# A change to a kernel

A Trainium2 kernel in raw Bass. Each change is traced through the code before it is run; then its result is given, and at the end why.

## The reference

~~~python
import numpy as np
import jax
import jax.numpy as jnp
def _softmax(x, axis=-1):
    return jax.nn.softmax(x, axis=axis)
def _gelu(x):
    return jax.nn.gelu(x, approximate=True)
def _silu(x):
    return jax.nn.silu(x)
def _sigmoid(x):
    return jax.nn.sigmoid(x)
def _layernorm(x, axis=-1, eps=1e-05):
    m = jnp.mean(x, axis=axis, keepdims=True)
    v = jnp.var(x, axis=axis, keepdims=True)
    return (x - m) / jnp.sqrt(v + eps)
def _scatter_add(tgt, idx, src, axis=0):
    return tgt.at[idx].add(src)
def _segment_sum(src, seg, n):
    return jax.ops.segment_sum(src, seg, n)
kernel_name = 'mk_adj_ffn_d1_adj_r2_06478b'
def setup_inputs(seed: int=0):
    np.random.seed(seed)
    _w = jnp.asarray
    def _rec_inputs():
        import jax
        import jax.numpy as jnp
        _gk = jax.random.key(seed)
        x = -0.0002928 + 1 * jax.random.normal(jax.random.fold_in(_gk, 1), (16, 512, 256), jnp.float32)
        _a = jax.random.bernoulli(jax.random.fold_in(_gk, 2), 0.03125, (16, 512, 512))
        _a = jnp.logical_or(_a, jnp.swapaxes(_a, -1, -2))
        _a = jnp.logical_or(_a, jnp.eye(512, dtype=bool))
        adj = _a.astype(jnp.int32)
        return (x, adj)
    x, adj = _rec_inputs()
    def _L0_gnn_setup():
        import jax, jax.numpy as jnp
        import numpy as np
        B, N, H, NH = (8, 512, 256, 8)
        DK = H // NH
        key = jax.random.key(seed)
        ks = jax.random.split(key, 6)
        x = jax.random.normal(ks[0], (B, N, H), dtype=jnp.float32)
        adj = jax.random.randint(ks[1], (B, N, N), 0, 2, dtype=jnp.int32)
        adj = jnp.maximum(adj, jnp.eye(N, dtype=jnp.int32)[None])
        s = 1.0 / np.sqrt(H)
        Wq = jax.random.normal(ks[2], (H, H), dtype=jnp.float32) * s
        Wk = jax.random.normal(ks[3], (H, H), dtype=jnp.float32) * s
        Wv = jax.random.normal(ks[4], (H, H), dtype=jnp.float32) * s
        Wg = jax.random.normal(ks[5], (H, 2 * H), dtype=jnp.float32) * (1.0 / np.sqrt(2 * H))
        bg = jnp.zeros((H,), dtype=jnp.float32)
        return {'x': x, 'adj': adj, 'Wq': Wq, 'Wk': Wk, 'Wv': Wv, 'Wg': Wg, 'bg': bg}
    _L0_gnn_all = _L0_gnn_setup()
    _L0_gnn_in = {k: v for k, v in _L0_gnn_all.items() if k in ('Wq', 'Wk', 'Wv', 'Wg', 'bg')}
    del _L0_gnn_all
    def _L0_ffn_setup():
        import jax, jax.numpy as jnp
        import numpy as np
        B, T, H = (2, 1024, 256)
        E, K, INTER = (8, 2, 512)
        key = jax.random.key(seed)
        ks = jax.random.split(key, 8)
        s_h = 1.0 / np.sqrt(H)
        s_i = 1.0 / np.sqrt(INTER)
        return {'x': jax.random.normal(ks[0], (B, T, H), dtype=jnp.float32), 'router_w': jax.random.normal(ks[1], (H, E), dtype=jnp.float32) * s_h, 'Wg': jax.random.normal(ks[2], (E, H, INTER), dtype=jnp.float32) * s_h, 'Wu': jax.random.normal(ks[3], (E, H, INTER), dtype=jnp.float32) * s_h, 'Wd': jax.random.normal(ks[4], (E, INTER, H), dtype=jnp.float32) * s_i, 'Sg': jax.random.normal(ks[5], (H, INTER), dtype=jnp.float32) * s_h, 'Su': jax.random.normal(ks[6], (H, INTER), dtype=jnp.float32) * s_h, 'Sd': jax.random.normal(ks[7], (INTER, H), dtype=jnp.float32) * s_i}
    _L0_ffn_all = _L0_ffn_setup()
    _L0_ffn_in = {k: v for k, v in _L0_ffn_all.items() if k in ('router_w', 'Wg', 'Wu', 'Wd', 'Sg', 'Su', 'Sd')}
    del _L0_ffn_all
    return {'x': x, 'adj': adj, 'L0_gnn_Wq': _L0_gnn_in['Wq'], 'L0_gnn_Wk': _L0_gnn_in['Wk'], 'L0_gnn_Wv': _L0_gnn_in['Wv'], 'L0_gnn_Wg': _L0_gnn_in['Wg'], 'L0_gnn_bg': _L0_gnn_in['bg'], 'L0_ffn_router_w': _L0_ffn_in['router_w'], 'L0_ffn_Wg': _L0_ffn_in['Wg'], 'L0_ffn_Wu': _L0_ffn_in['Wu'], 'L0_ffn_Wd': _L0_ffn_in['Wd'], 'L0_ffn_Sg': _L0_ffn_in['Sg'], 'L0_ffn_Su': _L0_ffn_in['Su'], 'L0_ffn_Sd': _L0_ffn_in['Sd']}
def reference(x, adj, L0_gnn_Wq, L0_gnn_Wk, L0_gnn_Wv, L0_gnn_Wg, L0_gnn_bg, L0_ffn_router_w, L0_ffn_Wg, L0_ffn_Wu, L0_ffn_Wd, L0_ffn_Sg, L0_ffn_Su, L0_ffn_Sd):
    import jax
    import jax.numpy as jnp
    def _L0_gnn_ref(x, adj, Wq, Wk, Wv, Wg, bg):
        import jax, jax.numpy as jnp
        import numpy as np
        B, N, H, NH = (8, 512, 256, 8)
        DK = H // NH
        b, n, h = x.shape
        q = (x @ Wq.T).reshape(b, n, NH, DK)
        k = (x @ Wk.T).reshape(b, n, NH, DK)
        v = (x @ Wv.T).reshape(b, n, NH, DK)
        scores = jnp.einsum('bqhd,bkhd->bhqk', q, k) / jnp.sqrt(jnp.float32(DK))
        mask = (adj != 0)[:, None, :, :]
        scores = jnp.where(mask, scores, -jnp.inf)
        attn = jax.nn.softmax(scores, axis=-1)
        c = jnp.einsum('bhqk,bkhd->bqhd', attn, v).reshape(b, n, h)
        gate = jax.nn.sigmoid(jnp.concatenate([c, x], axis=2) @ Wg.T + bg)
        return gate * x + (1.0 - gate) * c
    def _L0_ffn_ref(x, router_w, Wg, Wu, Wd, Sg, Su, Sd):
        import jax, jax.numpy as jnp
        import numpy as np
        B, T, H = (2, 1024, 256)
        E, K, INTER = (8, 2, 512)
        b, t, h = x.shape
        flat = x.reshape(b * t, h)
        n = flat.shape[0]
        full_scores = jax.nn.softmax(flat @ router_w, axis=-1)
        w, idx = jax.lax.top_k(full_scores, K)
        w = w / jnp.sum(w, axis=-1, keepdims=True)
        cw = jnp.zeros((n, E), dtype=flat.dtype).at[jnp.arange(n)[:, None], idx].add(w)
        g = jnp.einsum('nh,ehi->eni', flat, Wg)
        u = jnp.einsum('nh,ehi->eni', flat, Wu)
        y = jnp.einsum('eni,eih->enh', jax.nn.silu(g) * u, Wd)
        out = jnp.einsum('ne,enh->nh', cw, y)
        out = out + jax.nn.silu(flat @ Sg) * (flat @ Su) @ Sd
        return out.reshape(b, t, h)
    x = x + _L0_gnn_ref(_layernorm(x, axis=-1), adj, L0_gnn_Wq, L0_gnn_Wk, L0_gnn_Wv, L0_gnn_Wg, L0_gnn_bg)
    x = x + _L0_ffn_ref(_layernorm(x, axis=-1), L0_ffn_router_w, L0_ffn_Wg, L0_ffn_Wu, L0_ffn_Wd, L0_ffn_Sg, L0_ffn_Su, L0_ffn_Sd)
    return x
_drawn_inputs = setup_inputs
def setup_inputs(seed=0):
    import zlib
    import numpy as np
    out = dict(_drawn_inputs(seed))
    spreads = {'L0_gnn_bg': (0.0, 0.27)}
    factors = {}
    for name, (base, spread) in spreads.items():
        noise = np.random.default_rng([zlib.crc32(name.encode()), seed]).standard_normal(out[name].shape)
        drawn = base * np.exp(spread * noise) if base else spread * noise
        out[name] = jnp.asarray(drawn.astype(out[name].dtype))
    for name, factor in factors.items():
        out[name] = (out[name] * factor).astype(out[name].dtype)
    return out
~~~

## The kernel

This version passes the check below. Parts that the changes do not touch are left out, as marked.

~~~python
from collections import namedtuple
from contextlib import ExitStack
import concourse.bass as bass
from concourse import mybir
P = 128
F32 = mybir.dt.float32
F32R = mybir.dt.float32r
# ... lines 8 to 13 stand in the diff
LN_EPS = 1e-5
MASKED = -1e30
BLOCK = 512
XW = 256 + 4
UNIT_AT = {"L0": 0, "M0": 1, "Q1": 2, "K1": 4, "V0": 6, "V1": 8, "C0": 10, "C1": 11, "R0": 12, "Z0": 14, "Z1": 15, "Z2": 16,
           "Z3": 17, "P0": 18, "P1": 19, "Q0": 22, "K0": 24, "X0": 29, "X1": 30}
HALVES = "QKV"
ACT_AT = {"exp": 5}
DVE_AT = {"choose": 3, "mark": 4, "weigh": 6, "place": 14, "stat": 12, "var": 12, "bias0": 4, "bias1": 16, "gate": (17, 19),
          "x1": (18, 20), "stat2": (19, 21), "var2": 23}
# ... lines 24 to 37 left out
def seam(nb, slots, count, slot, step, prepare=None):
# ... lines 39 to 47 left out
    for n in range(count):
        for q in range(4):
            step(n, q)
            if 4 * n + q < len(groups):
# ... lines 52 to 58 stand in the diff
    DK = D // NH
    KF = D // P
    HPT = P // DK
    SCALE = float(DK) ** -0.5
# ... lines 63 to 68 left out
    RING = 8
    GRP = 4
    TB_ = 2 * GRP
    HALF = 2 * P
    POS = NH * NT
    if True:
        def sb(name, shape, dt=F32):
            return held.enter_context(nc.sbuf_tensor(name, shape, dt))
        def sem(name):
            return sems.enter_context(nc.semaphore(name))
        S = banks[0:2]
        T = banks[2:4]
        C = banks[4]
# ... lines 82 to 100 left out
        ct = [sb(f"ct{i}", [P, N]) for i in range(2)]
        nmax = sb("nmax", [P, RING])
# ... lines 103 to 105 left out
        ct_h = sb("ct_h", [P, KF, N], F32R)
        ct_l = sb("ct_l", [P, KF, N], F32R)
        z = sb("z", [P, NT, D])
        diff = sb("diff", [P, NT, D])
        x1 = sb("x1", [P, NT, D])
        W0, W1, WE, WT = D, D + 1, D + 2, D + 3
        wg_h = sb("wg_h", [P, 2 * KF, D], F32R)
        wg_l = sb("wg_l", [P, 2 * KF, D], F32R)
        bgt = sb("bgt", [P, D])
        bgh = sb("bgh", [P, D], F32R)
        bg2 = sb("bg2", [P, D], F32R)
        pick2 = sb("pick2", [P, P], F32R)
        rw = sb("rw", [P, KF, E])
        rw_wide = sb("rw_wide", [P, KF, DK])
# ... lines 120 to 125 left out
        tok_i = sb("tok_i", [P, NT], I32)
# ... lines 127 to 132 left out
        mv2 = sb("mv2", [P, NT, 2])
# ... lines 134 to 136 left out
        rstd2 = sb("rstd2", [P, NT])
# ... lines 138 to 141 left out
        ef = sb("ef", [P, NT, 2])
# ... lines 143 to 160 left out
        g_full = sem("g_full")
# ... lines 162 to 178 left out
        s_xn2 = sem("s_xn2")
        s_st = sem("s_st")
        s_rt = sem("s_rt")
        s_el = sem("s_el")
        s_rt0 = sem("s_rt0")
# ... lines 184 to 189 stand in the diff
        RT_EF = RT_IX + 1
        RT_OH = RT_EF + 1
# ... lines 192 to 218 left out
        def has(b, name, att, pre, post):
            kind = name[0]
# ... lines 221 to 224 left out
        def unit(b, name):
            return (b + 1) * NU + ORDER.index(name)
# ... lines 227 to 234 left out
        def behind(b, p, lag, att):
            if p >= lag:
                return b, p - lag, att
            before = att if not isinstance(b, int) else 0 < b <= NB
# ... lines 239 to 241 left out
        def pieces(b, p):
            if b == NB and p == UNIT_AT["R0"]:
                return [u for u in PIECES[p] if u[0] != "R0"]
            if b == NB and p == SEAM_RANKS:
                return [("R0", 0, True)] + PIECES[p]
            return PIECES[p]
        def f32(t):
            return t.bitcast(F32)
        def first(b):
            return isinstance(b, int) and b == -1
        def send_head(eng, r, part=range(3)):
            m, j = r // HPT, r % HPT
            for rows in part:
# ... lines 255 to 340 left out
        def tensor(pe):
# ... lines 342 to 346 left out
            def turn(out, src, kf):
                for i in range(NT):
                    last = pe.transpose(out[:, P * i:P * i + P], src[:, i, P * kf:P * kf + P], ident[:, :])
                return last
            def do_unit(b, par, name, piece, end):
# ... lines 352 to 366 left out
                if name[0] == "P":
                    pe.wait_ge(s_xn, B * NT + NT)
                    last = turn(o, xn, k)
                elif name[0] in "QK":
# ... lines 371 to 374 left out
                    xs = s if k == 0 else 1 - s
                    c0 = (D if name[0] == "K" else 0) + P * k
                    last = split(o[:, :], wqkv_h[:, piece, c0:c0 + P], wqkv_l[:, piece, c0:c0 + P],
                                 xt_h[xs][:, piece, :], xt_l[xs][:, piece, :], piece == 0, piece == KF - 1)
                elif name[0] == "V":
                    i = 2 * k + piece
                    for kf in range(KF):
                        last = split(o[:, D * piece:D * piece + D], xt_h[1 - s][:, kf, P * i:P * i + P],
                                     xt_l[1 - s][:, kf, P * i:P * i + P], wqkv_h[:, kf, 2 * D:],
                                     wqkv_l[:, kf, 2 * D:], kf == 0, kf == KF - 1)
                elif name[0] == "C":
                    pe.wait_ge(s_norm, A * 2 + 2)
                    last = turn(o, c_tok, k)
                elif name[0] == "Z":
# ... lines 389 to 395 left out
                    for kf in range(KF):
                        pe.wait_ge(g_free, unit(b, f"C{kf}") + 1)
                        last = split(o[:, 0:D], ct_h[:, kf, tok], ct_l[:, kf, tok],
                                     wg_h[:, kf, :], wg_l[:, kf, :], False, kf == KF - 1)
                elif name[0] == "X":
                    pe.wait_ge(s_xn2, A * NT + NT)
                    last = turn(o, xn2, k)
# ... lines 403 to 412 left out
                elif name[0] == "R":
# ... lines 414 to 419 left out
                    last = pe.matmul(oe, ones_b[:, :], msum[:, :].rearrange("p (o e) -> p o e", o=1)
# ... lines 421 to 423 left out
            def at(b, p):
# ... lines 425 to 436 left out
                if was:
# ... lines 438 to 441 left out
                    for kt in range(NT):
                        last = pe.transpose(T[ep % 2][:, P * kt:P * kt + P],
# ... lines 444 to 452 left out
                if was and ep % TB_ == 0:
# ... lines 454 to 459 left out
                    for kt in range(NT):
                        for j in range(GRP):
                            last = pe.matmul(C[DK * j:DK * j + DK, HALF * r:HALF * r + HALF],
# ... lines 463 to 466 left out
                if was and ep % 16 == 0:
                    g = ep // 16
                    pe.wait_ge(s_ct, eb * 2 + g + 1)
                    for i in range(NT):
                        last = pe.transpose(C[:, P * i:P * i + P], ct[g][:, P * i:P * i + P], ident[:, :])
# ... lines 472 to 560 left out
        def vector(dve):
# ... lines 562 to 567 left out
            def split_qkv():
                dve.wait_ge(s_set, 3)
                dve.tensor_tensor(wqkv_l[:, 0, :], zf[:, 0:3 * D], f32(wqkv_h[:, 0, :]), ALU.subtract).then_inc(s_lo, 1)
                dve.tensor_tensor(wqkv_l[:, 1, :], df[:, 0:3 * D], f32(wqkv_h[:, 1, :]), ALU.subtract).then_inc(s_lo, 1)
# ... lines 572 to 578 stand in the diff
                dve.tensor_copy(bgh[:, :], bgt[:, :]).then_inc(s_set, 1)
                dve.wait_ge(s_pick, 2)
                dve.tensor_copy(rw_wide[:, :, 0:E], rw[:, :, :]).then_inc(s_pick, 1)
                dve.wait_ge(s_set, 5)
                dve.tensor_tensor(wg_l[:, :, :], x1[:, :, :], f32(wg_h[:, :, :]), ALU.subtract).then_inc(s_lo, 1)
                dve.tensor_tensor(bg2[:, :], bgt[:, :], f32(bgh[:, :]), ALU.subtract).then_inc(s_lo, 1)
# ... lines 585 to 682 left out
            def mark(A):
# ... lines 684 to 686 left out
                dve.tensor_tensor(oh, ef[:, :, :].rearrange("p i (k o) -> p (i k) o", o=1)
                                  .to_broadcast([P, 2 * NT, E]),
                                  iota_e[:, :].rearrange("p (o e) -> p o e", o=1)
                                  .to_broadcast([P, 2 * NT, E]), ALU.is_equal).then_inc(s_rt, 1)
                dve.wait_ge(s_rt, rt + RT_OH)
                ohk = oh.rearrange("p (i k) e -> p i k e", k=2)
                dve.tensor_tensor(mb[:, :, :], ohk[:, :, 0, :], ohk[:, :, 1, :], ALU.add).then_inc(s_rt, 1)
                dve.tensor_tensor(dl[:, :], mx8[:, :, 1], mx8[:, :, 0], ALU.subtract).then_inc(s_rt, 1)
                dve.wait_ge(s_rt, rt + RT_MB)
                dve.tensor_reduce(msd[:, :], mb[:, :, :].rearrange("p i e -> p e i"), AX_X,
# ... lines 697 to 711 stand in the diff
                dve.wait_ge(g_full, unit(b, "R0") + 1)
                low(b, par, "R0")
                dve.tensor_tensor(msum[:, :], msum[:, :], msd[:, :], ALU.add).then_inc(s_rt, 1)
                dve.wait_ge(g_free, unit(b, "R0") + 1)
                oh = onehot[:, :, :].rearrange("p (i k) e -> p i k e", k=2)
                dve.tensor_tensor(pick[:, :, :, :], oh, posb[:, :, :].rearrange("p i (o e) -> p i o e", o=1)
                                  .to_broadcast([P, NT, 2, E]), ALU.mult).then_inc(s_rt, 1)
                dve.wait_ge(s_rt, rt + RT_PICK)
# ... lines 720 to 798 left out
        def pool(pool):
# ... lines 800 to 805 left out
            for m in (ident, ident_b):
                pool.affine_select(out=m[:, :], in_=m[:, :], compare_op=ALU.not_equal, fill=1.0, base=0,
                                   pattern=[[-1, P]], channel_multiplier=1).then_inc(s_const, 1)
            pool.affine_select(out=below[:, :], in_=below[:, :], compare_op=ALU.is_gt, fill=0.0, base=0,
                               pattern=[[1, P]], channel_multiplier=-1).then_inc(s_const, 1)
# ... lines 811 to 824 stand in the diff
                if p in SCATTER_AT and 2 <= b <= NB:
                    if att:
                        pool.wait_ge(s_full, b * POS + p)
                        pool.nop().then_inc(s_held_pool, 1)
# ... lines 829 to 839 left out
                if post and p in (POOL_AT["diff"], POOL_AT["x1"]):
                    pool.wait_ge(s_norm, A * 2 + 2)
                    pool.wait_ge(s_xp, A * 32 + 32)
                    if p == POOL_AT["diff"]:
                        pool.wait_ge(s_mix, A * 4)
                        pool.tensor_tensor(diff[:, :, :], xnp[:, :, :], c_tok[:, :, :],
                                           ALU.subtract).then_inc(s_d, 1)
                    else:
                        pool.wait_ge(s_st, A * 32)
                        pool.wait_ge(s_xn2, A * NT)
                        pool.tensor_tensor(x1[:, :, :], xp[:, :, :], c_tok[:, :, :],
                                           ALU.add).then_inc(s_d, 1)
                if post and p == POOL_AT["rstd2"]:
                    pool.wait_ge(s_stat2, A * (2 * NT + 1) + 2 * NT + 1)
# ... lines 854 to 864 stand in the diff
def ffn_phase(nc, sems, held, banks, att, w_dram, xt2_dram, x1_dram, xg_dram, out, ident, msum, s_scat, nb, slots,
              region, experts, inter):
    D = out.shape[1]
    TOKENS = nb * BLOCK
    KF = D // P
    MT = inter // P
    NT = BLOCK // P
    SH = nb
    HB = BLOCK // 2
# ... lines 874 to 884 left out
    assert SH % 2 == 0 and NR % 2 == 1 and NT % 2 == 0
    MAXB = TOKENS // BLOCK
    def is_half(r):
        return r in (5, 11, 16, 22, 27, 33) or r == NR - 1
    def tiles(n):
        return NT // 2 if n >= SH and is_half(n - SH) else NT
    def place_of(r):
        halves = sum(is_half(q) for q in range(r))
        return halves if is_half(r) else r - halves
# ... lines 894 to 900 stand in the diff
            return held.enter_context(nc.sbuf_tensor(name, shape, dt))
        def sem(name):
            return sems.enter_context(nc.semaphore(name))
        GB, UB, TB, OB = banks[0:2], banks[2:4], banks[4:6], banks[6:8]
        raw1 = sb("raw1", [P, WC])
        wh1, wl1 = (sb(name, [P, WC], F32R) for name in ("wh1", "wl1"))
        xh0, xl0 = (sb(name, [P, KF, BLOCK], F32R) for name in ("xh0", "xl0"))
        xb0 = sb("xb0", [P, NT, XW])
        xb1 = sb("xb1", [P, NT, XW])
# ... lines 910 to 916 left out
        xh, xl, xb, ah, al = [xh0, xh1], [xl0, xl1], [xb0, xb1], [ah0, ah1], [al0, al1]
        fones = sb("fones", [P, P], BF16)
        pad = sb("pad", [P, NT, XW])
        padi = sb("padi", [P, NT], I32)
# ... lines 921 to 929 left out
        ef = sb("eft", [P, experts])
# ... lines 931 to 961 left out
        htab_e = sb("htab_e", [P, NHALF], I32)
        htab_r = sb("htab_r", [P, NHALF], I32)
        tstart = sb("tstart", [P, experts])
        ends = sb("ends", [P, experts], I32)
        own = sb("own", [P, 1])
        wa = sb("wa", [P, NT])
        wb = sb("wb", [P, NT])
# ... lines 969 to 974 stand in the diff
        s_ones = sem("s_ones")
        s_k = sem("s_k")
        s_cnt = sem("s_cnt")
        s_tb = sem("s_tb")
        s_th = sem("s_th")
        s_pad = sem("s_pad")
        s_tail = sem("s_tail")
# ... lines 982 to 994 stand in the diff
        u_full = sem("u_full")
# ... lines 996 to 1001 left out
        s_held_dve, s_held_pool, s_held_sp = (sem(f"f_held_{e}") for e in ("dve", "pool", "sp"))
# ... lines 1003 to 1010 left out
        def flat(s):
            return xb[s][:, :, :].rearrange("p i w -> p (i w)")[:, 0:KF * BLOCK]
# ... lines 1013 to 1016 left out
        def pool(pool, scatter):
# ... lines 1018 to 1027 left out
            def add(n, s, first):
# ... lines 1029 to 1045 left out
        def sync(sp):
# ... lines 1047 to 1054 left out
            def load_weights(n, s):
                r = n - SH
                c = place_of(r)
                e = sp.value_load((htab_e if is_half(r) else tab_e)[0:1, c:c + 1], min_val=0, max_val=experts - 1)
                sp.dma_start(raw[s][:, :], w_dram[bass.ds(e, 1)].rearrange("o p c -> p (o c)")).then_inc(s_raw[s], 16)
            def load_routed(n, s):
                r, tl = n - SH, tiles(n)
# ... lines 1062 to 1069 stand in the diff
                for part in range(3):
                    c = slice(CH * part, CH * part + CH)
# ... lines 1072 to 1082 left out
            def load_expert(n):
                s = n % 2
                if n == SH - 1:
                    sp.wait_ge(s_tb, TB_N)
# ... lines 1087 to 1096 stand in the diff
                    sp.wait_ge(s_scat, nb * 2 * NT * 16)
                    sp.wait_ge(s_tail, experts * 16)
                    sp.wait_ge(s_pad, 32)
                load_routed(n + 1, 1 - s)
            def body(n):
                s, shared, before, after = flags(n)
                if before is None:
                    return
                if n + 1 == SH - 2:
                    sp.wait_ge(att.s_st, nb * 32)
                if after:
                    sp.wait_ge(x_lo, n * KF)
                    sp.nop().then_inc(s_held_sp, 1)
                    load_shared(n + 1, 1 - s)
                if SH - 2 <= n <= NBLK - 3:
                    load_expert(n + 1)
                if n == HALF_TABLES:
                    sp.wait_ge(s_tb, TB_N)
                    sp.dma_start(out[TOKENS:TOKENS + BLOCK].rearrange("(q p) d -> p q d", p=P),
                                 pad[:, :, 0:D]).then_inc(s_pad, 16)
                    sp.dma_start(xg_dram[UNUSED:UNUSED + BLOCK].rearrange("(q p) d -> p q d", p=P),
                                 pad[:, :, :]).then_inc(s_pad, 16)
                if HALF_TABLES <= n < HALF_TABLES + experts // 2:
                    for e in range(2 * (n - HALF_TABLES), 2 * (n - HALF_TABLES) + 2):
                        row = sp.value_load(ends[0:1, e:e + 1], min_val=0, max_val=(experts - 1) * region + TOKENS)
                        sp.dma_start(xg_dram[bass.ds(row, BLOCK)].rearrange("(p q) d -> p q d", q=NT),
                                     pad[:, :, :]).then_inc(s_tail, 16)
                if before:
                    for j in range(2):
                        sp.wait_ge(s_y[j], n)
                    sp.dma_start(run_of(out, n - 1), yb[1 - s][:, :, :]).then_inc(s_yb[1 - s], 16)
                    if after:
                        load_x1(n + 1, 1 - s)
            def end():
                for t in range(2):
# ... lines 1132 to 1147 stand in the diff
                return pe.matmul(out_, ll, rh, start=False, stop=last)
            def gate_up(n, s, m, shared):
                ws = wslot(s, shared)
                cols = P * tiles(n)
                if m == 0:
                    pe.wait_ge(x_lo, n * 2 + 2)
# ... lines 1154 to 1157 left out
                for w, (bank, free, full) in enumerate([(GB, s_sg, g_full), (UB, s_am, u_full)]):
# ... lines 1159 to 1162 left out
                    for k in range(KF):
                        c = CH * w + inter * k + P * m
                        last = split(bank[m % 2][:, 0:cols], wh[ws][:, c:c + P], wl[ws][:, c:c + P],
                                     xh[s][:, k, 0:cols], xl[s][:, k, 0:cols], k == 0, k == KF - 1)
                    last.then_inc(full, 1)
            def down(n, s, shared):
# ... lines 1169 to 1171 left out
                for j in range(2):
# ... lines 1173 to 1176 left out
                    for ii in range(tiles(n) // 2):
                        i = tiles(n) // 2 * j + ii
                        for m in range(MT):
                            c = 2 * CH + D * m
                            last = split(OB[j][:, D * ii:D * ii + D], ah[s][:, m, P * i:P * i + P],
                                         al[s][:, m, P * i:P * i + P], wh[ws][:, c:c + D], wl[ws][:, c:c + D],
                                         m == 0, m == MT - 1)
                    last.then_inc(y_full, 1)
            def count_tokens():
                pe.wait_ge(s_ones, 1)
                pe.wait_ge(att.s_rt, nb * att.RT)
                pe.wait_ge(att.g_free, att.unit(nb + 1, "R0") + 1)
                pe.matmul(TB[0][:, 0:experts], fones[:, :], msum[:, :], start=True, stop=True).then_inc(s_cnt, 1)
            def quarter(n, q):
                s, shared, before, after = flags(n)
                if n == COUNT and q == 0:
# ... lines 1193 to 1217 stand in the diff
                if first:
                    act.wait_ge(s_yb[s], SH // 2 * 16)
                else:
                    act.wait_ge(s_acc, acc(n - 1 - SH))
                for j in range(2):
                    act.wait_ge(y_full, n * 2 + j + 1)
                    for ii in range(tiles(n) // 2):
                        i = tiles(n) // 2 * j + ii
                        last = act.activation(yb[s][:, i, :], OB[j][:, D * ii:D * ii + D], ACT.Copy,
                                              scale=wt[n % RING][:, i:i + 1])
                    last.then_inc(s_y[j], 1)
            def silu(n, s, m):
                k0 = n * MT + m
                cols = P * tiles(n)
                act.wait_ge(g_full, k0 + 1)
                if not (isinstance(k0, int) and k0 < 2):
                    act.wait_ge(s_am, k0 - 1)
                act.activation(sg[m % 2][:, 0:cols], GB[m % 2][:, 0:cols], ACT.Silu).then_inc(s_sg, 1)
                act.wait_ge(s_am, k0 + 1)
                act.activation(ah[s][:, m, 0:cols], am[m % 2][:, 0:cols], ACT.Copy).then_inc(s_ah, 1)
            def prepare(p):
                if p == FIRST_HIGH:
                    high(0, 0, True)
            def quarter(n, q):
# ... lines 1242 to 1247 stand in the diff
                        out_(n - 1, 1 - s, n <= SH + 2)
                if n == NBLK - 1 and q == MT - 1:
                    out_(n, s, False)
            return prepare, quarter
        def vector(dve):
            step = [0]
            def chain(ins):
                step[0] += 1
                ins.then_inc(s_tb, 1)
# ... lines 1257 to 1262 left out
            def low(s, part, before):
                dve.wait_ge(s_wh, before + part + 1)
                c = slice(CH * part, CH * part + CH)
                dve.tensor_tensor(wl[s][:, c], raw[s][:, c], f32(wh[s][:, c]), ALU.subtract).then_inc(s_wl, 1)
            def high_routed(n, s, part):
                dve.wait_ge(s_raw[s], (n - SH - s) * 8 + 16)
                if not (isinstance(n, int) and n == SH):
                    if part < 2:
                        dve.wait_ge(u_full, (n - 1) * MT)
                    else:
                        dve.wait_ge(y_full, (n - 1) * 2)
# ... lines 1274 to 1285 stand in the diff
                dve.wait_ge(s_sg, k0 + 1)
                if not (isinstance(k0, int) and k0 < 2):
                    dve.wait_ge(s_al, k0 - 1)
                cols = P * tiles(n)
                dve.tensor_tensor(am[m % 2][:, 0:cols], sg[m % 2][:, 0:cols], UB[m % 2][:, 0:cols],
                                  ALU.mult).then_inc(s_am, 1)
                dve.wait_ge(s_ah, k0 + 1)
                dve.tensor_tensor(al[s][:, m, 0:cols], am[m % 2][:, 0:cols], f32(ah[s][:, m, 0:cols]),
                                  ALU.subtract).then_inc(s_al, 1)
            def out_shared(n, s):
                dve.wait_ge(s_x1b[s], (n - s) * 8 + 16)
                if not isinstance(n, int) or n >= 2:
                    dve.wait_ge(s_yb[s], (n - s) * 8)
                for j in range(2):
                    dve.wait_ge(y_full, n * 2 + j + 1)
                    dve.tensor_tensor(yb[s][:, 2 * j:2 * j + 2, :], OB[j][:, :].rearrange("p (i d) -> p i d", d=D),
                                      x1b[s][:, 2 * j:2 * j + 2, :], ALU.add).then_inc(s_y[j], 1)
            def take(n, s):
# ... lines 1304 to 1322 stand in the diff
                dve.memset(pad[:, :, :], 0.0).then_inc(s_k, 1)
                dve.memset(px[:, :], 0.0).then_inc(s_k, 1)
                dve.memset(pr[:, :], float(UNUSED)).then_inc(s_k, 1)
                dve.wait_ge(s_k, K0)
                dve.tensor_copy(kf_[:, :], ki[:, :]).then_inc(s_k, 1)
                dve.tensor_scalar(kh_[:, :], ki[:, :], float(HB), None, ALU.add).then_inc(s_k, 1)
                dve.tensor_copy(sf[:, :], si[:, :]).then_inc(s_k, 1)
# ... lines 1330 to 1336 stand in the diff
                dve.tensor_scalar(jr[:, :], jf[:, :], float(BLOCK), None, ALU.mult).then_inc(s_k, 1)
                dve.wait_ge(s_k, K1 + 2)
                dve.wait_ge(s_cnt, 1)
                chain(dve.tensor_copy(cnt[:, :], TB[0][:, 0:experts]))
                def count_over(limits, result):
                    chain(dve.tensor_tensor(cmp[:, :, :], over(cnt[:, :], [P, experts, MAXB], "p (e o) -> p e o"),
                                            over(limits[:, :], [P, experts, MAXB], "p (o k) -> p o k"), ALU.is_gt))
                    chain(dve.tensor_reduce(result[:, :], cmp[:, :, :], AX_X, ALU.add))
# ... lines 1345 to 1413 left out
            def prepare(p):
                if p in SHARED_AT:
                    part = SHARED_AT[p]
                    if part == 0:
                        dve.wait_ge(att.g_full, att.unit(nb - 1, "V1") + 1)
                        dve.wait_ge(att.s_xnst, nb * 16)
                    dve.wait_ge(s_raws[part], 16)
# ... lines 1421 to 1427 stand in the diff
                    dve.wait_ge(att.t_full, nb * slots)
                if q == 0 and after is False:
# ... lines 1430 to 1433 left out
                if q == 1:
# ... lines 1435 to 1440 left out
                        tables()
# ... lines 1442 to 1448 stand in the diff
                        low_routed(n + 1, 1 - s, 2)
# ... lines 1450 to 1453 left out
def f32(t):
    return t.bitcast(F32)
def program(nc, x, adj, wqkv, wgate, bg, router_w, w_all, out):
    nb, n, d = x.shape
    experts = router_w.shape[1]
    inter = w_all.shape[2] * P // (3 * d)
    tokens = nb * n
    region = tokens + BLOCK
    assert XW == d + 4 and n == BLOCK
    xn_dram = nc.dram_tensor("xn_dram", (tokens, d), F32, kind="Internal").ap()
    x1_dram = nc.dram_tensor("x1_dram", (tokens, d), F32, kind="Internal").ap()
    xt2_dram = nc.dram_tensor("xt2_dram", (nb, P, n * d // P), F32, kind="Internal").ap()
    xg_dram = nc.dram_tensor("xg_dram", (experts * region + BLOCK, XW), F32, kind="Internal").ap()
    with ExitStack() as ctx:
        def sb(name, shape, dt=F32):
# ... lines 1469 to 1482 stand in the diff
            block = held.enter_context(nc.Block())
# ... lines 1484 to 1553 left out
~~~

## The check

Each version is built for the chip and then run in the instruction-level simulator with its race detector on. The run must end, and the outputs must be finite and agree with the reference within bounds. A version can fail by a data race, a semaphore race, a deadlock, NaN or inf, wrong values, a read of memory that it has not written, or a refusal by the build. The simulator fills memory that was never written with NaN and refuses most reads of bytes that still belong to an earlier tile.

## Change 1, to the kernel above

~~~diff
--- before.py
+++ after.py
@@ -8,6 +8,7 @@
 BF16 = mybir.dt.bfloat16
 I32 = mybir.dt.int32
 U32 = mybir.dt.uint32
+U16 = mybir.dt.uint16
 ALU = mybir.AluOpType
 ACT = mybir.ActivationFunctionType
 AX_X = mybir.AxisListType.X
@@ -52,7 +53,7 @@
                 for b, p in groups[4 * n + q]:
                     slot(b, p)
 def attention_phase(nc, sems, held, banks, x, adj, wqkv, wgate, bg, router_w, xn_dram, x1_dram, xt2_dram, xg_dram,
-                    ident, msum, xn2, idx, s_scat, region):
+                    ident, msum, xn2, xs, idx, s_scat, region):
     NB, N, D = x.shape
     NT = N // P
     NH = 8
@@ -184,6 +185,7 @@
         s_lo = sem("s_lo")
         s_half = sem("s_half")
         s_pick = sem("s_pick")
+        s_halves = sem("s_halves")
         s_held_pe, s_held_dve, s_held_pool, s_held_sp = (sem(f"s_held_{e}") for e in ("pe", "dve", "pool", "sp"))
         RT_MAX = NT
         RT_IX = RT_MAX + NT
@@ -572,7 +574,7 @@
             def prepare():
                 dve.memset(msum[:, :], 0.0).then_inc(s_rt0, 1)
                 dve.wait_ge(s_const, 9)
-                dve.tensor_scalar(xn2[:, :, WT], tok_i[:, :], -float(N), None, ALU.add).then_inc(s_rt0, 1)
+                dve.tensor_scalar(xs[:, :, WT], tok_i[:, :], -float(N), None, ALU.add).then_inc(s_rt0, 1)
                 dve.tensor_copy(iota_e[:, :], iota_i[:, :]).then_inc(s_rt0, 1)
                 dve.wait_ge(s_rt0, 3)
                 dve.tensor_scalar(start_e[:, :], iota_e[:, :], float(region), None, ALU.mult).then_inc(s_rt0, 1)
@@ -697,15 +699,15 @@
                                   ALU.add).then_inc(s_rt, 1)
             def weigh(A):
                 rt = A * RT
-                wv = xn2[:, :, W0:W1 + 1]
+                wv = xs[:, :, W0:W1 + 1]
                 dve.wait_ge(s_el, A + 1)
                 dve.wait_ge(s_scat, A * 16 * 2 * NT)
                 dve.tensor_scalar(ea[:, :], el[:, :], 1.0, None, ALU.add).then_inc(s_rt, 1)
                 dve.wait_ge(s_rt, rt + RT_EA)
                 dve.reciprocal(wv[:, :, 0], ea[:, :]).then_inc(s_rt, 1)
                 dve.wait_ge(s_rt, rt + RT_W0)
-                dve.tensor_copy(xn2[:, :, WE], ef[:, :, 0]).then_inc(s_rt, 1)
-                dve.tensor_scalar(xn2[:, :, WT], xn2[:, :, WT], float(N), None, ALU.add).then_inc(s_rt, 1)
+                dve.tensor_copy(xs[:, :, WE], ef[:, :, 0]).then_inc(s_rt, 1)
+                dve.tensor_scalar(xs[:, :, WT], xs[:, :, WT], float(N), None, ALU.add).then_inc(s_rt, 1)
                 dve.tensor_tensor(wv[:, :, 1], el[:, :], wv[:, :, 0], ALU.mult).then_inc(s_rt, 1)
             def place(b, par):
                 rt = (b - 2) * RT
@@ -811,14 +813,17 @@
             pool.iota(iota_i[:, :], [[1, E]], base=0, channel_multiplier=0).then_inc(s_const, 1)
             pool.iota(tok_i[:, :], [[P, NT]], base=0, channel_multiplier=1).then_inc(s_const, 1)
             pool.wait_ge(s_half, 1)
+            xs_half = xs[:, :, :].bitcast(U16)
+            xn2_half = xn2[:, :, :].bitcast(U16).rearrange("p i (d h) -> p i d h", h=2)
             def scatter(A, j):
                 if j == 0:
                     pool.wait_ge(s_rt, A * RT + RT_IDX)
                     pool.nop().then_inc(s_held_pool, 1)
+                    pool.wait_ge(s_halves, A * 2 + 2)
                 i, k = j // 2, j % 2
                 pool.indirect_dma_start(
                     out=xg_dram, out_offset=bass.IndirectOffsetOnAxis(ap=idx[:, i, k:k + 1], axis=0),
-                    in_=xn2[:, i, :], in_offset=None).then_inc(s_scat, 16)
+                    in_=xs[:, i, :], in_offset=None).then_inc(s_scat, 16)
             def at(b, p):
                 par, att, pre, post = flags(b)
                 B, A = b + 1, b - 1
@@ -854,11 +859,18 @@
                     pool.tensor_tensor(rstd2[:, :], vr2[:, :], mhalf[:, :], ALU.pow).then_inc(s_rstd2, 1)
                 if post and p == POOL_AT["xn2"]:
                     pool.wait_ge(s_rstd2, A + 1)
+                    if A > 0:
+                        pool.wait_ge(g_full, unit(b - 1, "X1") + 1)
+                        pool.nop().then_inc(s_held_pool, 1)
+                        pool.wait_ge(s_halves, A * 2)
+                    for i in range(NT):
+                        pool.tensor_scalar(xn2[:, i, :], x1[:, i, :], mv2[:, i, 0:1], rstd2[:, i:i + 1],
+                                           ALU.subtract, ALU.mult).then_inc(s_xn2, 1)
                     pool.wait_ge(s_scat, A * 16 * 2 * NT)
                     pool.nop().then_inc(s_held_pool, 1)
-                    for i in range(NT):
-                        pool.tensor_scalar(xn2[:, i, 0:D], x1[:, i, :], mv2[:, i, 0:1], rstd2[:, i:i + 1],
-                                           ALU.subtract, ALU.mult).then_inc(s_xn2, 1)
+                    pool.wait_ge(s_xn2, A * NT + NT)
+                    for h in range(2):
+                        pool.tensor_copy(xs_half[:, :, D * h:D * h + D], xn2_half[:, :, :, 1 - h]).then_inc(s_halves, 1)
             return at, scatter
         return Attention(sync, tensor, scalar, vector, pool, unit, RT, s_done, t_free, t_full, pv, s_rt, g_full, g_free,
                          s_st, s_ref, s_xnst)
@@ -894,7 +906,7 @@
     def acc(r):
         return 16 * sum(tiles(SH + q) for q in range(r))
     assert sum(is_half(r) for r in range(NR)) == NHALF
-    W0, W1, WE, WT = D, D + 1, D + 2, D + 3
+    W0, W1, WE, WT = range(4)
     UNUSED = experts * region
     if True:
         def sb(name, shape, dt=F32):
@@ -969,6 +981,8 @@
         RING = 4
         wt = [sb(f"wt{i}", [P, NT]) for i in range(RING)]
         ix = [sb(f"ix{i}", [P, NT], U32) for i in range(RING)]
+        xt16 = [sb(f"xt16_{s}", [P, 2 * KF, BLOCK], U16) for s in range(2)]
+        xm = [sb(f"xm{s}", [P, NT, XW - D]) for s in range(2)]
         raw0 = sb("raw0", [P, WC])
         wh0, wl0 = (sb(name, [P, WC], F32R) for name in ("wh0", "wl0"))
         raw, wh, wl = [raw0, raw1], [wh0, wh1], [wl0, wl1]
@@ -982,13 +996,15 @@
         s_raws = [sem(f"s_raws{t}") for t in range(3)]
         s_raw = [sem(f"s_raw{s}") for s in range(2)]
         s_xb = [sem(f"s_xb{s}") for s in range(2)]
+        s_xt = [sem(f"s_xt{s}") for s in range(2)]
+        s_xm = [sem(f"s_xm{s}") for s in range(2)]
+        s_word = sem("s_word")
         s_x1b = [sem(f"s_x1b{s}") for s in range(2)]
         s_yb = [sem(f"s_yb{s}") for s in range(2)]
         s_acc = sem("s_acc")
         s_wh = sem("s_wh")
         s_wl = sem("s_wl")
         s_tk = sem("s_tk")
-        x_full = sem("x_full")
         x_hi = sem("x_hi")
         x_lo = sem("x_lo")
         g_full = sem("g_fullb")
@@ -1062,8 +1078,10 @@
                 c = place_of(r)
                 row = sp.value_load((htab_r if is_half(r) else tab_r)[0:1, c:c + 1], min_val=0,
                                     max_val=UNUSED + (HB if is_half(r) else 0))
-                sp.dma_start(xb[s][:, 0:tl, :], xg_dram[bass.ds(row, P * tl)].rearrange("(p i) d -> p i d", i=tl)
-                             ).then_inc(s_xb[s], 16)
+                tokens = xg_dram[bass.ds(row, P * tl)]
+                sp.dma_start_transpose(xt16[s][:, :, 0:P * tl], tokens.bitcast(U16)[:, 0:2 * D]).then_inc(s_xt[s], 16)
+                sp.dma_start(xm[s][:, 0:tl, :], tokens[:, D:XW].rearrange("(i p) c -> p i c", p=P)
+                             ).then_inc(s_xm[s], 16)
             def weights():
                 for h in range(len(att.s_ref)):
                     sp.wait_ge(att.s_ref[h], nb * 48)
@@ -1087,10 +1105,8 @@
                     sp.wait_ge(s_th, TH_N)
                 sp.wait_ge(s_wl, 3 if n <= SH else parts(n - 1, False) + 3)
                 load_weights(n + 1, 1 - s)
-                if n <= SH:
-                    sp.wait_ge(x_lo, n * KF)
-                else:
-                    sp.wait_ge(x_full, (n - SH) * KF)
+                if n > SH:
+                    sp.wait_ge(s_word, (n - SH) * 2)
                     sp.wait_ge(s_tk, (n - SH) * TK)
                 sp.nop().then_inc(s_held_sp, 1)
                 if n == SH - 1:
@@ -1132,16 +1148,6 @@
                     sp.wait_ge(s_yb[t], SH // 2 * 16)
             return weights, first, second, body, end
         def tensor(pe):
-            def turn(n, s):
-                pe.wait_ge(s_xb[s], (n - s) * 8 + 16)
-                for k in range(KF):
-                    if n > SH:
-                        pe.wait_ge(x_lo, n * 2 + k - 1)
-                    elif k == 0:
-                        pe.wait_ge(s_tb, 1)
-                    for i in range(tiles(n)):
-                        last = pe.transpose(TB[k][:, P * i:P * i + P], xb[s][:, i, P * k:P * k + P], ident[:, :])
-                    last.then_inc(x_full, 1)
             def split(out_, lh, ll, rh, rl, first, last):
                 pe.matmul(out_, lh, rh, start=first, stop=False)
                 pe.matmul(out_, lh, rl, start=False, stop=False)
@@ -1193,25 +1199,30 @@
                     count_tokens()
                 gate_up(n, s, q, shared)
                 if q == 1:
-                    if after is False:
-                        turn(n + 1, 1 - s)
                     if before is not None:
                         down(n - 1, 1 - s, before)
                 if n == NBLK - 1 and q == MT - 1:
                     down(n, s, False)
             return quarter
         def scalar(act):
+            def words(n, s):
+                tl = P * tiles(n)
+                act.wait_ge(s_xt[s], (n - SH - s) * 8 + 16)
+                act.wait_ge(x_lo, (n - 1) * KF)
+                halves = flat(s).bitcast(U16).rearrange("p (k t h) -> p k t h", k=KF, h=2)
+                for h in range(2):
+                    act.activation(halves[:, :, 0:tl, 1 - h], xt16[s][:, KF * h:KF * h + KF, 0:tl],
+                                   ACT.Copy).then_inc(s_word, 1)
             def high(n, s, shared):
                 if shared:
                     act.wait_ge(s_xb[s], (n - s) * 8 + 16)
-                    if not isinstance(n, int) or n >= 2:
-                        act.wait_ge(u_full, (n - 1) * MT)
+                else:
+                    act.wait_ge(s_word, (n - SH) * 2 + 2)
+                if n >= 2:
+                    act.wait_ge(u_full, (n - 1) * MT)
+                cols = P * tiles(n)
                 for k in range(KF):
-                    if not shared:
-                        act.wait_ge(x_full, (n - SH) * 2 + k + 1)
-                    cols = P * tiles(n)
-                    act.activation(xh[s][:, k, 0:cols],
-                                   flat(s)[:, BLOCK * k:BLOCK * k + BLOCK] if shared else TB[k][:, 0:cols],
+                    act.activation(xh[s][:, k, 0:cols], flat(s)[:, BLOCK * k:BLOCK * k + cols],
                                    ACT.Copy).then_inc(x_hi, 1)
             def out_(n, s, first):
                 act.wait_ge(s_tk, (n - SH) * TK + TK)
@@ -1242,6 +1253,8 @@
                 s, shared, before, after = flags(n)
                 silu(n, s, q)
                 if q == 1:
+                    if after is False:
+                        words(n + 1, 1 - s)
                     if after is not None:
                         high(n + 1, 1 - s, after)
                     if before is False:
@@ -1274,12 +1287,11 @@
                 high(s, part)
             def low_routed(n, s, part):
                 low(s, part, parts(n, False))
-            def low_x(n, s, shared):
+            def low_x(n, s):
                 for k in range(KF):
                     dve.wait_ge(x_hi, n * 2 + k + 1)
                     cols = P * tiles(n)
-                    dve.tensor_tensor(xl[s][:, k, 0:cols], flat(s)[:, BLOCK * k:BLOCK * k + BLOCK] if shared else
-                                      TB[k][:, 0:cols], f32(xh[s][:, k, 0:cols]), ALU.subtract).then_inc(x_lo, 1)
+                    dve.tensor_tensor(xl[s][:, k, 0:cols], flat(s)[:, BLOCK * k:BLOCK * k + cols], f32(xh[s][:, k, 0:cols]), ALU.subtract).then_inc(x_lo, 1)
             def mul(n, s, m):
                 k0 = n * MT + m
                 dve.wait_ge(u_full, k0 + 1)
@@ -1304,19 +1316,19 @@
                 r, tl = n - SH, tiles(n)
                 t0 = r * TK
                 c = place_of(r)
-                dve.wait_ge(s_xb[s], (n - s) * 8 + 16)
+                dve.wait_ge(s_xm[s], (n - SH - s) * 8 + 16)
                 if n >= SH + RING:
                     dve.wait_ge(s_acc, acc(r - RING + 1))
                 if n > SH:
                     dve.wait_ge(s_tk, t0)
                 dve.nop().then_inc(s_held_dve, 1)
                 dve.tensor_copy(own[:, :], (hef if is_half(r) else tef)[:, c:c + 1]).then_inc(s_tk, 1)
-                dve.tensor_copy(ix[n % RING][:, 0:tl], xb[s][:, 0:tl, WT]).then_inc(s_tk, 1)
+                dve.tensor_copy(ix[n % RING][:, 0:tl], xm[s][:, 0:tl, WT]).then_inc(s_tk, 1)
                 dve.wait_ge(s_tk, t0 + 2)
-                dve.scalar_tensor_tensor(out=wa[:, 0:tl], in0=xb[s][:, 0:tl, WE], scalar=own[:, 0:1],
-                                         in1=xb[s][:, 0:tl, W0], op0=ALU.is_equal, op1=ALU.mult).then_inc(s_tk, 1)
-                dve.scalar_tensor_tensor(out=wb[:, 0:tl], in0=xb[s][:, 0:tl, WE], scalar=own[:, 0:1],
-                                         in1=xb[s][:, 0:tl, W1], op0=ALU.not_equal, op1=ALU.mult).then_inc(s_tk, 1)
+                dve.scalar_tensor_tensor(out=wa[:, 0:tl], in0=xm[s][:, 0:tl, WE], scalar=own[:, 0:1],
+                                         in1=xm[s][:, 0:tl, W0], op0=ALU.is_equal, op1=ALU.mult).then_inc(s_tk, 1)
+                dve.scalar_tensor_tensor(out=wb[:, 0:tl], in0=xm[s][:, 0:tl, WE], scalar=own[:, 0:1],
+                                         in1=xm[s][:, 0:tl, W1], op0=ALU.not_equal, op1=ALU.mult).then_inc(s_tk, 1)
                 dve.wait_ge(s_tk, t0 + 4)
                 dve.tensor_tensor(wt[n % RING][:, 0:tl], wa[:, 0:tl], wb[:, 0:tl], ALU.add).then_inc(s_tk, 1)
             def count_blocks():
@@ -1330,7 +1342,7 @@
                 dve.tensor_copy(of[:, :, :], oi[:, :, :]).then_inc(s_k, 1)
                 dve.tensor_copy(ef[:, :], ei[:, :]).then_inc(s_k, 1)
                 dve.tensor_copy(jf[:, :], ji[:, :]).then_inc(s_k, 1)
-                dve.tensor_copy(pad[:, :, WT], padi[:, :]).then_inc(s_k, 1)
+                dve.tensor_copy(pad[:, :, D + WT], padi[:, :]).then_inc(s_k, 1)
                 dve.memset(ones_e[:, :], 1.0).then_inc(s_k, 1)
                 dve.wait_ge(s_k, K1)
                 dve.tensor_scalar(est[:, :], ef[:, :], float(region), None, ALU.mult).then_inc(s_k, 1)
@@ -1421,7 +1433,7 @@
                     high(SW, part)
                     low(SW, part, 0)
                 if p == FIRST_LOW:
-                    low_x(0, 0, True)
+                    low_x(0, 0)
             def quarter(n, q):
                 s, shared, before, after = flags(n)
                 if n == 0 and q == 0:
@@ -1442,7 +1454,7 @@
                     if n == HALF_TABLES:
                         half_tables()
                     if after is not None:
-                        low_x(n + 1, 1 - s, after)
+                        low_x(n + 1, 1 - s)
                     if after is False:
                         take(n + 1, 1 - s)
                         high_routed(n + 1, 1 - s, 2)
@@ -1469,14 +1481,15 @@
             return ctx.enter_context(nc.sbuf_tensor(name, shape, dt))
         ident = sb("ident", [P, P])
         msum = sb("msum", [P, experts], BF16)
-        xn2 = sb("xn2", [P, n // P, XW])
+        xn2 = sb("xn2", [P, n // P, d])
+        xs = sb("xs", [P, n // P, XW])
         idx = sb("idx", [P, n // P, 2], U32)
         banks = [ctx.enter_context(nc.psum_tensor(f"bank{i}", [P, 512], F32)) for i in range(8)]
         s_scat = ctx.enter_context(nc.semaphore("s_scat"))
         slots = 8 * (n // P)
         with ExitStack() as held:
             att = attention_phase(nc, ctx, held, banks, x, adj, wqkv, wgate, bg, router_w, xn_dram, x1_dram, xt2_dram,
-                                  xg_dram, ident, msum, xn2, idx, s_scat, region)
+                                  xg_dram, ident, msum, xn2, xs, idx, s_scat, region)
         with ExitStack() as held:
             ffn = ffn_phase(nc, ctx, held, banks, att, w_all, xt2_dram, x1_dram, xg_dram, out, ident, msum, s_scat, nb,
                             slots, region, experts, inter)
~~~

### Trace

**Step 1, inventory.**
- A `U16` dtype and an argument `xs` are added, and `s_halves` is new.
- `prepare` and `weigh` move the columns `W0`, `W1`, `WE`, `WT` from `xn2` to `xs`.
- `scatter` waits on `s_halves` and sends `xs` rows to `xg_dram`.
- The Pool slot "xn2" gets new waits, writes `xn2`, then copies half-words into `xs`.
- In the FFN, `W0..WT` become 0..3. `xt16`, `xm`, `s_xt`, `s_xm` and `s_word` appear, and `x_full` goes.
- `load_routed` becomes a transposing DMA plus a small DMA.
- `load_expert` waits on `s_word`, and `turn` on the PE is removed.
- `words` is new, `high` and `low_x` now read `flat(s)` for the routed blocks too, and `take` reads `xm`.
- The `pad` column becomes `D + WT`. `xn2` becomes 256 wide and `xs` 260 wide.

**Step 2, layout of a row.** `xs_half[:, :, D * h:D * h + D]` takes `xn2_half[:, :, :, 1 - h]`. For h=0, u16 columns 0..255 hold the high halves of features 0..255; for h=1, columns 256..511 hold the low halves. In fp32 terms these are columns 0..255, so `W0 = D` starts clear of them. The transpose reads u16 columns 0..511 into `xt16[p, kk, t]`, column 128·kk+p. `words` puts kk 0,1 (high) at half index 1 and kk 2,3 (low) at index 0. With k=2, t=512, h=2 the view covers 2048 u16, which is 1024 fp32, matching `flat(s)`. Values are rebuilt exactly: a u16 through fp32 arithmetic loses nothing, since 65535 is below 2^24.

**Step 3, token order.** Transposed columns are t = 128·i + p. `xm` uses `"(i p) c -> p i c"`, so weights and indices agree with column i, p. `take` uses `xm` columns 0..3 for the row's columns 256..259, and `pad[:, :, D + WT]` is column 259. The mapping agrees for half blocks too (tl=2, 256 tokens). Pad features are zero in both halves.

**Step 4, who orders `xn2` and `xs`?** For A=0 the slot writes `xn2` with no wait on earlier readers; there are none. For A=1 (b=2) it waits for unit(1,"X1"), the transposes of A=0, and `s_halves` 2, the old copies. Then `s_scat` must reach 1·16·8=128, all scatters of A=0, before `xs` is overwritten. The wait `s_xn2, A * NT + NT` precedes the copies. The scatter of A waits `A * 2 + 2`, and its weights come before `RT_IDX`. For A=15 the same holds, with `s_scat` 1920 and `s_halves` 30 then 32. Does DVE touch the same bytes? It writes only columns 256..259: in `weigh` after `dve.wait_ge(s_scat, A * 16 * 2 * NT)`, and in `prepare` before any scatter. This is ordered. Whether slot placement adds a cycle rests on unprinted tables; the `s_scat` wait already stood in this slot.

**Step 5, FFN loads.** SH=16. `load_expert(15)` loads block 16 into slot 0, and `load_expert(16)` loads 17 into slot 1: both first uses. `load_expert(17)` waits `s_word` 2 and `s_tk` TK, i.e. block 16 consumed, before reusing slot 0. Counts: n=16 gives `s_xt[0]` 16, n=17 gives `s_xt[1]` 16, n=18 gives `s_xt[0]` 32. `s_xm` is the same. One load per slot is in flight, so a count cannot be met by another load. The removed `x_lo` wait protected `xb`, which this DMA no longer writes. All transposes go out on SP, so they form one stream in the sense of the Trainium skill's DMA page, and the corruption between streams does not arise.

**Step 6, `xb`, `xh`, `xl`.** `words(16, 0)` waits `x_lo` 30, so `low_x` through block 14 is finished with slot 0, and its `high` reads too. `high` waits `s_word` 2, then `u_full` 15·4=60, meaning gate/up of block 14 is complete, so `xh[0]` is free. `low_x` waits `x_hi`. For the last block the forms are the same, with `cols` 256 in both the producer and the readers. No unordered access shows.

**Step 7, removed `turn`.** Its waits on `s_tb` and `x_lo` guarded `TB` overwrites. After the change the only printed `TB` write is the count matmul, read under `s_cnt`. Nothing printed still waits on `x_full`.

**Step 8, operands.** Pool copies u16 in SBUF at step 2, which is legal. ScalarE writes u16 to SBUF, not PSUM, so the narrow-write rule of PSUM does not apply. The transpose is 2-byte, into SBUF, issued from SP: within the limits of the DMA page. Added space is about 12 KiB per partition (`xs` 4160 bytes, `xt16` 8192, `xm` 128, less 64). The total cannot be formed from the printed lines. `xt16` also shifts `raw0`, `wh0`, `wl0` against attention's freed addresses; the deciding lines are left out.

**Step 9, what bits does the scatter move?** `in_=xs[:, i, :]` is an fp32 operand, and `xg_dram` is fp32. fp32 columns 0..127 hold pairs of high halves; the upper half of each is a normal value's high half, so these are finite. Columns 128..255 hold pairs of low halves. The upper 16 bits of such a word are the low mantissa bits of an odd feature of `xn2`, which is `(x1 - mean) * rstd` and so practically random there. Bits 14..7 of that half become the exponent. All ones occurs about once in 256. Each row has 128 such words, so one scatter of 128 rows carries about 64 fp32 NaN or infinity patterns. This happens at A=0, the first scatter, whatever the schedule.

**Step 10, does that matter?** A copy moves bits, and the consumer reads them as `U16`, so the final values would be right. But the DMA is typed F32: its source and destination contain NaN as fp32. The check counts a NaN or infinity on the way as a failure, and unwritten memory is itself marked with NaN. The u16 copies and the u16 transpose avoid typed fp32 words; `scatter` alone does not. Whether the finite test covers DMA operands is not printed, so this stays a strong possibility.

**Step 11, weighing.** Ordering, counts and layout close. The one certain abnormal fact is fp32 NaN and infinity patterns written to `xg_dram` by the first indirect DMA. Behind it rank an SBUF total that cannot be formed and the moved addresses. The forecast is that a non-finite value is reported at the scatter. Should the test not look at DMA data, the version would pass, its riskiest access then being the reuse of `xt16`, closed by `sp.wait_ge(s_word, (n - SH) * 2)`.

Verdict before the run: it produces NaN or inf (chance of passing: 42 in 100).

### Result

The version produced NaN or inf.

~~~text
NonfiniteError: xs has 40 nan elements, 0.1201923076923077%
~~~

## Trying a fix

Steps 9 and 10 found it. The message's percentage gives 33280 elements, 128 × 260, which is exactly `in_=xs[:, i, :]`; its 40 NaN elements are packed low halves typed `F32`. The repair must type both ends of this scatter as integers.

~~~diff
--- before.py
+++ after.py
@@ -823,6 +823,6 @@
                 i, k = j // 2, j % 2
                 pool.indirect_dma_start(
-                    out=xg_dram, out_offset=bass.IndirectOffsetOnAxis(ap=idx[:, i, k:k + 1], axis=0),
-                    in_=xs[:, i, :], in_offset=None).then_inc(s_scat, 16)
+                    out=xg_dram.bitcast(I32), out_offset=bass.IndirectOffsetOnAxis(ap=idx[:, i, k:k + 1], axis=0),
+                    in_=xs[:, i, :].bitcast(I32), in_offset=None).then_inc(s_scat, 16)
             def at(b, p):
                 par, att, pre, post = flags(b)
~~~

Both ends become `I32`, so no word is interpreted as a float and no cast arises; 260 elements per row, offsets and counts stay. The later loads read features as `U16` and only finite columns as `F32`. The risk is a refusal of the bitcast in the indirect DMA, or a second fault in the transposing load or `words`, which the stopped run may not have reached. No space is added, so passing is likely. Chance of passing: 82 in 100.

The patched version passed the check.

The run confirms that nothing else failed once the scatter was typed `I32`; the patched version was not run on a chip. It moves the same bytes, in the same order, as the failing version, so the patch only quiets the check, by stating what the words are. It gives up no overlap and keeps the whole change. The printed code shows no other float read of packed columns: `xm` loads only the four metadata columns.

## Why change 1 failed

The deciding rule, that a DMA source typed float must be finite even where only bits move, comes from the message. Before the change each scattered feature word was one finite fp32 value, so the type and the content agreed.

A chip should not be harmed by the failing version: the Trainium skill's DMA page describes the default operation as memcpy, with a cast where dtypes differ, and here both ends are `F32`; `words` rebuilds the features from U16.

The trace in hindsight. The forecast was right, though the chance of 42 in 100 left the matter close. Step 9 decided it, and step 10 picked out `scatter` as the F32 reader. Recounted, 128 rows · 128 words = 16384, and 16384 / 256 = 64 patterns expected under uniform bits, an estimate of the same order as the 40 reported.

Step 10's open doubt, whether DMA operands are tested, is settled for the source: it is.

Step 4's slot placement and step 8's space total and moved addresses rested on left-out lines. Those were doubts rather than faults; the patched version keeps the same byte sizes and slots, so in the simulator they hold. Step 8's 12 KiB stands: 4160 + 8192 + 128 − 64 = 12416 bytes.

To carry over. When a change packs raw half-words into a buffer declared as a float, check the dtype of every later access to the packed bytes, DMA sources included: this checker tests a DMA source as floats where the view that reads it has a float dtype, even where only bits are moved.
